# A change to a kernel

A Trainium2 kernel in raw Bass. Each change is traced through the code before it is run; then its result is given, and at the end why.

## The inputs

From the reference program:

~~~python
kernel_name = 'mk_metaformer_d1_conv_nchw256_0f2dba'
_drawn_inputs = setup_inputs
def setup_inputs(seed: int = 0):
    np.random.seed(seed)
    _w = jnp.asarray
    def _rec_inputs():
        import jax
        import jax.numpy as jnp
        _gk = jax.random.key(seed)
        x = -0.0009896 + 1 * jax.random.normal(jax.random.fold_in(_gk, 1), (2, 256, 56, 56), jnp.float32)
        return x
    x = _rec_inputs()
    def _L0_conv_setup():
        import jax, jax.numpy as jnp
        import numpy as np
        K = 7
        NH = 8
        def _window_start(L, k):
            i = jnp.arange(L)
            return jnp.clip(i - k // 2, 0, L - k)
        key = jax.random.key(seed)
        ks = jax.random.split(key, 5)
        B, C, H, W = (2, 256, 56, 56)
        return {'x': jax.random.normal(ks[0], (B, C, H, W), dtype=jnp.float32), 'w_qkv': jax.random.normal(ks[1], (3 * C, C), dtype=jnp.float32) * 0.02, 'b_qkv': jnp.zeros((3 * C,), dtype=jnp.float32), 'rpb': jax.random.normal(ks[2], (NH, 2 * K - 1, 2 * K - 1), dtype=jnp.float32) * 0.02, 'w_proj': jax.random.normal(ks[3], (C, C), dtype=jnp.float32) * 0.02, 'b_proj': jnp.zeros((C,), dtype=jnp.float32)}
    _L0_conv_all = _L0_conv_setup()
    _L0_conv_in = {k: v for k, v in _L0_conv_all.items() if k in ('w_qkv', 'b_qkv', 'rpb', 'w_proj', 'b_proj', )}
    del _L0_conv_all
    def _L0_ffn_setup():
        import jax, jax.numpy as jnp
        import numpy as np
        TOP_K = 2
        key = jax.random.key(seed)
        ks = jax.random.split(key, 4)
        B, L, D, H, E = (8, 4096, 256, 1024, 8)
        s = 0.02
        return {'x': jax.random.normal(ks[0], (B, L, D), jnp.float32), 'Wg': jax.random.normal(ks[1], (D, E), jnp.float32) * s, 'bg': jnp.zeros((E,), jnp.float32), 'W1': jax.random.normal(ks[2], (E, D, H), jnp.float32) * s, 'b1': jnp.zeros((E, H), jnp.float32), 'W2': jax.random.normal(ks[3], (E, H, D), jnp.float32) * s, 'b2': jnp.zeros((E, D), jnp.float32)}
    _L0_ffn_all = _L0_ffn_setup()
    _L0_ffn_in = {k: v for k, v in _L0_ffn_all.items() if k in ('Wg', 'bg', 'W1', 'b1', 'W2', 'b2', )}
    del _L0_ffn_all
    return {
        "x": x,
        "L0_conv_w_qkv": _L0_conv_in["w_qkv"],
        "L0_conv_b_qkv": _L0_conv_in["b_qkv"],
        "L0_conv_rpb": _L0_conv_in["rpb"],
        "L0_conv_w_proj": _L0_conv_in["w_proj"],
        "L0_conv_b_proj": _L0_conv_in["b_proj"],
        "L0_ffn_Wg": _L0_ffn_in["Wg"],
        "L0_ffn_bg": _L0_ffn_in["bg"],
        "L0_ffn_W1": _L0_ffn_in["W1"],
        "L0_ffn_b1": _L0_ffn_in["b1"],
        "L0_ffn_W2": _L0_ffn_in["W2"],
        "L0_ffn_b2": _L0_ffn_in["b2"],
    }
def setup_inputs(seed=0):
    import zlib
    import numpy as np
    out = dict(_drawn_inputs(seed))
    spreads = {'L0_conv_b_qkv': (0.0, 0.1),
     'L0_conv_b_proj': (0.0, 0.1),
     'L0_ffn_bg': (0.0, 0.1),
     'L0_ffn_b1': (0.0, 0.307),
     'L0_ffn_b2': (0.0, 0.1)}
    factors = {'L0_conv_w_qkv': 3.096, 'L0_conv_rpb': 28.237}
    for name, (base, spread) in spreads.items():
        noise = np.random.default_rng([zlib.crc32(name.encode()), seed]).standard_normal(out[name].shape)
        drawn = base * np.exp(spread * noise) if base else spread * noise
        out[name] = jnp.asarray(drawn.astype(out[name].dtype))
    for name, factor in factors.items():
        out[name] = (out[name] * factor).astype(out[name].dtype)
    return out
~~~

## The kernel

This version passes the check below. Parts that the changes do not touch are left out, as marked.

~~~python
import math
import concourse.bass as bass
from concourse import mybir
from contextlib import ExitStack
F32 = mybir.dt.float32
F16 = mybir.dt.float16
BF16 = mybir.dt.bfloat16
I32 = mybir.dt.int32
U32 = mybir.dt.uint32
ALU = mybir.AluOpType
ACT = mybir.ActivationFunctionType
AX = mybir.AxisListType
B, C, H, W = 2, 256, 56, 56
TOKENS = B * H * W
KC = C // 128
NH, HD, WIN = 8, 32, 7
HALF = WIN // 2
QR, QC = 8, 8
TQ = QR * QC
QT = 112
HP = NH // 2
VW = 4 * HD + 2
VROW = HP * VW
KR, KCOL = QR + WIN - 1, QC + WIN - 1
KEYS = KR * KCOL
BANDS = H // QR
COLS = W // QC
BAND = QR * W
GROUPS = TOKENS // BAND
TPG = BAND // QT
TILES = TOKENS // QT
KC_ROWS = KR // 2
CK = KC_ROWS * KCOL
MODC = 24
NEG = -30000.0
BIAS_R, BIAS_C = KR + HALF * 2, KCOL + HALF * 2
PAD_R, PAD_C = BIAS_R + QR - 1, BIAS_C + QC - 1
RPB = 2 * WIN - 1
E, FH = 8, 1024
HC = FH // 128
ST = 256
CHOICES = 2 * TOKENS
NT = (CHOICES + E * (ST - 1)) // ST
SLOTS = NT * ST
CAP = TOKENS + ST
SPARE = 8 * ST
ROWS = E * CAP + SPARE
TAIL = C
ROW = TAIL + 1 + 2 * E
GPS, XS_RING = 4, 4
STEPS_C = (TOKENS // 128 + GPS - 1) // GPS
LAST_G = TOKENS // 128 - GPS * (STEPS_C - 1)
WSCALE = 64.0
EW = KC * FH
WCH = EW // 2
MAXT = (TOKENS + ST - 1) // ST
def row_offset(r):
    return 0 if r == 0 else (-2 * HALF if r == BANDS - 1 else -HALF)
def key_col(t):
    return min(max(QC * t - HALF, 0), W - KCOL)
def stage_a(nc, x, wqkv, bqk, brow, rpb, w1, ident, rpb_pad, rpb_cols, qk_hi, qk_lo, v_rows, bias, w1s):
    with ExitStack() as c:
        def sb(name, shape, dt):
            return c.enter_context(nc.sbuf_tensor(name, shape, dt))
        def sem(name):
            return c.enter_context(nc.semaphore(name))
        id_a = sb("a_ident", [128, 128], F32)
        w_f = sb("a_w", [128, KC, 3 * C], F32)
        w_hi = sb("a_w_hi", [128, KC, 3 * C], F16)
        w_lo = sb("a_w_lo", [128, KC, 3 * C], F16)
        b_qk = sb("a_b_qk", [128, 4], F32)
        b_f = sb("a_b_f", [128, 2 * C], F32)
        b_part = sb("a_b_part", [128, 2 * C], BF16)
        b_rows = sb("a_b_rows", [128, 2 * C], BF16)
        even = sb("a_even", [128, BAND], BF16)
        eps = sb("a_eps", [QT, 1], F32)
        xg = sb("a_x", [QT, 2, TPG, C], F32)
        xn = sb("a_xn", [QT, 2, TPG, C], F32)
        st6 = sb("a_st6", [QT, 2, TPG, 6], F32)
        st2 = sb("a_st2", [QT, 2, TPG, 2], F32)
        sd = sb("a_sd", [QT, 2, TPG], F32)
        rs = sb("a_rs", [QT, 2, TPG], F32)
        xt_hi = sb("a_xt_hi", [128, 2, KC, BAND], F16)
        xt_lo = sb("a_xt_lo", [128, 2, KC, BAND], F16)
        o_hi = sb("a_o_hi", [128, 2, 4, BAND], F16)
        o_lo = sb("a_o_lo", [128, 2, 4, BAND], F16)
        v_sb = sb("a_v", [QT, 2, TPG * HP, VW], F16)
        w1_in = sb("a_w1_in", [128, 2, WCH], F32)
        pad = sb("a_pad", [NH, PAD_R, PAD_C], F32)
        ps_t = c.enter_context(nc.psum_tensor("a_ps_t", [128, KC, 512], F32))
        ps_q = c.enter_context(nc.psum_tensor("a_ps_q", [128, 4, 512], F32))
        ps_v = c.enter_context(nc.psum_tensor("a_ps_v", [128, 2, 512], F32))
        consts = sem("a_consts")
        ident_in = sem("a_ident_in")
        scaled = sem("a_scaled")
        w_ok = sem("a_w_ok")
        x_in = [sem(f"a_x_in{i}") for i in range(2)]
        x_used = sem("a_x_used")
# ... lines 99 to 105 stand in the diff
        q_ok = sem("a_q_ok")
        qh_ok = sem("a_qh_ok")
        qk_out = sem("a_qk_out")
        v_ok = sem("a_v_ok")
        vh_ok = sem("a_vh_ok")
        vl_ok = sem("a_vl_ok")
        v_free = sem("a_v_free")
        v_out = sem("a_v_out")
        b_step = sem("a_b_step")
        even_ok = sem("a_even_ok")
        w1_ld = [sem(f"a_w1_ld{i}") for i in range(2)]
        w1_hi = sem("a_w1_hi")
        w1_free = sem("a_w1_free")
        stored_hi = [sem(f"a_stored_hi{i}") for i in range(2)]
        stored_lo = [sem(f"a_stored_lo{i}") for i in range(2)]
        stored_v = [sem(f"a_stored_v{i}") for i in range(2)]
        pad_step = sem("a_pad_step")
        pad_in = sem("a_pad_in")
        def chunk(ps, m):
            return ps[:, m, 0:BAND].rearrange("p (r t w) -> p r w t", r=QR, t=COLS) if m < 2 else ps[:, m, 0:BAND]
        def kept(buf, s, m):
            return buf[:, s, m, :].rearrange("p (r w t) -> p r w t", r=QR, t=COLS) if m < 2 else buf[:, s, m, :]
        def v_part(s, b, n):
            return v_sb[:, s, 2 * b * HP:2 * (b + 1) * HP, n * (2 * HD + 2):n * (2 * HD + 2) + 2 * HD]
        def v_sum(b):
            return ps_v[0:QT, b, :].rearrange("p (a d) -> p a d", d=2 * HD)
        def w1_part(n, e, s):
            return w1s[:, bass.ds(e, 1), n, s * WCH:(s + 1) * WCH].rearrange("p a n -> p (a n)")
        with nc.Block() as block:
            @block.sync
            def _(sp):
                def load(s, tok):
                    sp.dma_start(xg[:, s], x[bass.ds(tok, BAND), :].rearrange("(t p) c -> p t c", p=QT)
                                 ).then_inc(x_in[s], 16)
# ... lines 140 to 150 stand in the diff
                    sp.wait_ge(qk_out, s + 1)
                    sp.dma_start(qk_hi[:, :, bass.ds(tok, BAND)], o_hi[:, s]).then_inc(stored_hi[s], 16)
                    sp.dma_start(qk_lo[:, :, bass.ds(tok, BAND)], o_lo[:, s]).then_inc(stored_lo[s], 16)
                    sp.wait_ge(v_out, s + 1)
                    sp.dma_start(v_rows[bass.ds(tok, BAND), :].rearrange("(t p) c -> p t c", p=QT),
                                 v_sb[:, s].rearrange("p (t h) d -> p t (h d)", t=TPG)).then_inc(stored_v[s], 16)
                load(0, 0)
                sp.dma_start(id_a[:, :], ident).then_inc(ident_in, 16)
                sp.dma_start(w_f[:, :, :], wqkv).then_inc(consts, 16)
                sp.dma_start(b_qk[:, :], bqk).then_inc(consts, 16)
                sp.dma_start(b_f[:, :], brow.to_broadcast([128, 2 * C])).then_inc(consts, 16)
# ... lines 162 to 185 stand in the diff
                dve.memset(eps[:, :], 1e-6)
                dve.sem_inc(stored_lo[0], 16)
                dve.sem_inc(stored_lo[1], 16)
                dve.sem_inc(v_free, 1)
                def normalise(s):
                    dve.wait_ge(x_in[s], 16)
                    dve.sem_inc(x_in[s], -16)
                    for t in range(TPG):
                        last = dve.bn_stats(st6[:, s, t, :], xg[:, s, t, :])
                    last.then_inc(stat, 1)
                    dve.wait_ge(stat, 1)
                    for t in range(TPG):
                        last = dve.bn_aggr(st2[:, s, t, :], st6[:, s, t, :])
                    last.then_inc(var_ok, 1)
                def scale(s):
                    dve.wait_ge(sd_ok, 1)
                    dve.sem_inc(sd_ok, -1)
                    dve.reciprocal(rs[:, s, :], sd[:, s, :]).then_inc(stat, 1)
                    dve.wait_ge(stat, 2)
                    dve.sem_inc(stat, -2)
# ... lines 206 to 219 stand in the diff
                        dve.wait_ge(qh_ok, m + 1)
                        if m < 2:
                            low = dve.tensor_tensor(kept(o_lo, s, m), chunk(ps_q, m), kept(o_hi, s, m), ALU.subtract)
# ... lines 223 to 231 stand in the diff
                    if not last:
                        low_half(1 - s)
                    for b in range(2):
                        dve.wait_ge(vh_ok, b + 1)
                        dve.tensor_tensor(v_part(s, b, 1), v_sum(b), v_part(s, b, 0), ALU.subtract).then_inc(vl_ok, 1)
                    dve.sem_inc(vh_ok, -2)
                    dve.wait_ge(vl_ok, 2)
                    dve.sem_inc(vl_ok, -2)
                    dve.sem_inc(v_out, 1)
                    dve.sem_inc(v_free, 1)
                def link(ins, n):
                    ins.then_inc(b_step, 1)
                    dve.wait_ge(b_step, n)
                def bias_rows():
                    link(dve.tensor_scalar(b_f[:, 0:C], b_f[:, 0:C], HD ** -0.5, None, ALU.mult), 1)
                    dve.memset(b_rows[96:128, :], 0.0)
                    dve.memset(even[:, :], 1.0 / 32)
                    for n in range(3):
                        link(dve.tensor_copy(b_part[:, :], b_f[:, :]), 2 * n + 2)
                        last = dve.tensor_copy(b_rows[32 * n:32 * n + 32, :], b_part[32 * n:32 * n + 32, :])
                        if n < 2:
# ... lines 253 to 273 stand in the diff
            def _(act):
                for s in range(2):
                    act.sem_inc(stored_hi[s], 16)
                    act.sem_inc(stored_v[s], 16)
                def roots(s):
                    act.wait_ge(var_ok, 1)
                    act.sem_inc(var_ok, -1)
                    act.activation(sd[:, s, :], st2[:, s, :, 1], ACT.Sqrt, bias=eps[:, :]).then_inc(sd_ok, 1)
                def high_half(s):
                    act.wait_ge(t_ok, 1)
                    act.sem_inc(t_ok, -1)
                    act.copy(xt_hi[:, s], ps_t[:, :, 0:BAND]).then_inc(hi_ok, 1)
                def w1_high(s, e):
                    act.wait_ge(w1_ld[s], 16)
                    act.sem_inc(w1_ld[s], -16)
# ... lines 289 to 297 stand in the diff
                        act.wait_ge(q_ok, m + 1)
                        if m < 2:
                            act.copy(kept(o_hi, s, m), chunk(ps_q, m)).then_inc(qh_ok, 1)
                        else:
                            act.activation(kept(o_hi, s, m), chunk(ps_q, m), ACT.Identity,
                                           bias=b_qk[:, m:m + 1]).then_inc(qh_ok, 1)
                    act.sem_inc(q_ok, -4)
                    if not last:
                        high_half(1 - s)
                    w1_high(s, e)
                    act.wait_ge(stored_v[s], 16)
                    act.sem_inc(stored_v[s], -16)
                    for b in range(2):
                        act.wait_ge(v_ok, b + 1)
                        act.copy(v_part(s, b, 0), v_sum(b)).then_inc(vh_ok, 1)
# ... lines 313 to 318 stand in the diff
                    w1_scaled(s)
# ... lines 320 to 328 stand in the diff
            @block.gpsimd
            def _(pool):
                def split_w1(s, e):
                    pool.wait_ge(w1_hi, 1)
                    pool.sem_inc(w1_hi, -1)
                    pool.tensor_tensor(w1_part(1, e, s), w1_in[:, s], w1_part(0, e, s), ALU.subtract).then_inc(w1_free, 1)
                pool.memset(pad[:, :, :], 0.0).then_inc(pad_step, 1)
                pool.wait_ge(pad_step, 1)
                pool.dma_start(pad[:, QR - 1:QR - 1 + RPB, QC - 1:QC - 1 + RPB], rpb).then_inc(pad_in, 16)
                pool.wait_ge(pad_in, 16)
                pool.dma_start(rpb_pad, pad[:, :, :]).then_inc(pad_in, 16)
                pool.wait_ge(pad_in, 32)
                for j in range(QC):
                    pool.dma_start(rpb_cols[j], rpb_pad[:, :, QC - 1 - j:QC - 1 - j + BIAS_C]).then_inc(pad_in, 16)
                for s in range(2):
                    split_w1(s, 0)
                pool.wait_ge(pad_in, 32 + 16 * QC)
                for i in range(QR):
                    for h in range(2):
                        pool.dma_start(bias[h * TQ + i * QC:h * TQ + (i + 1) * QC],
                                       rpb_cols[:, h * HP:(h + 1) * HP, QR - 1 - i:QR - 1 - i + BIAS_R, :]
                                       ).then_inc(pad_in, 16)
                with pool.Fori(0, GROUPS // 2) as i:
                    for s in range(2):
                        split_w1(s, i + 1)
                pool.wait_ge(pad_in, 32 + 16 * QC + 32 * QR)
            @block.tensor
            def _(pe):
# ... lines 357 to 364 stand in the diff
                                                id_a[0:QT, 0:QT])
                    last.then_inc(t_ok, 1)
                def step(s, last):
                    pe.wait_ge(xt_ok, 1)
                    pe.sem_inc(xt_ok, -1)
                    for m in range(4):
                        if m < 2:
                            pe.matmul(ps_q[:, m, 0:BAND], b_rows[:, m * 128:(m + 1) * 128], even[:, :], start=True, stop=False)
                        for n in range(3 * KC):
                            (w, xx), k = parts[n % 3], n // 3
                            mm = pe.matmul(ps_q[:, m, 0:BAND], w[:, k, m * 128:(m + 1) * 128], xx[:, s, k, :],
                                           start=n == 0 and m >= 2, stop=n == 3 * KC - 1)
                        mm.then_inc(q_ok, 1)
                    if not last:
                        transposes(1 - s)
                    pe.wait_ge(v_free, 1)
                    pe.sem_inc(v_free, -1)
                    for t in range(TPG):
                        out = ps_v[0:QT, t // 2, (t % 2) * C:(t % 2 + 1) * C]
                        pe.matmul(out, even[:, 0:QT], b_rows[:, C:2 * C], start=True, stop=False)
                        for n in range(3 * KC):
                            (w, xx), k = parts[n % 3], n // 3
                            mm = pe.matmul(out, xx[:, s, k, t * QT:(t + 1) * QT], w[:, k, 2 * C:3 * C],
                                           start=False, stop=n == 3 * KC - 1)
                        if t % 2:
                            mm.then_inc(v_ok, 1)
                transposes(0)
                pe.wait_ge(w_ok, 1)
                pe.wait_ge(even_ok, 1)
                with pe.Fori(0, GROUPS // 2 - 1):
                    for s in range(2):
                        step(s, False)
                step(0, False)
                step(1, True)
def stage_b(nc, qk_hi, qk_lo, v_rows, bias, q_mask, k_mask, ident16, attn):
    with ExitStack() as c:
        def sb(name, shape, dt):
            return c.enter_context(nc.sbuf_tensor(name, shape, dt))
        def sem(name):
            return c.enter_context(nc.semaphore(name))
        K2 = 2 * KEYS
        LANES = 2 * TQ
        PVW = 2 * HD + 2
        id_b = sb("b_ident", [128, 128], F16)
        q_st1 = sb("b_q1", [128, 2, HP, 2, BAND], F16)
        q_st2 = sb("b_q2", [96, 2, HP, 2, BAND], F16)
        k_st1 = sb("b_k1", [128, 2, HP, KR * W], F16)
        k_st2 = sb("b_k2", [96, 2, HP, KR * W], F16)
        v_st = sb("b_v", [CK, COLS, 2, VROW], F16)
        s_sb = sb("b_s", [LANES, 4, K2], F32)
        p16 = sb("b_p16", [LANES, 4, 2 * K2 + 32], F16)
        pt_sb = sb("b_pt", [CK, 4, 8, LANES], F16)
        neg_max = sb("b_neg_max", [LANES, 4, 2], F32)
        inv = sb("b_inv", [LANES, 2, HP], F32)
        o_sb = sb("b_o", [LANES, COLS, HP, HD], F32)
        ps_s = c.enter_context(nc.psum_tensor("b_ps_s", [128, 4, 512], F32))
        ps_p = c.enter_context(nc.psum_tensor("b_ps_p", [128, 2, 1024], F16))
        ps_o = c.enter_context(nc.psum_tensor("b_ps_o", [128, 2, 512], F32))
        ident_in = sem("b_ident_in")
        q_mask_in = sem("b_q_mask_in")
        band_in = [sem(f"b_band_in{i}") for i in range(2)]
        v_in = [sem(f"b_v_in{i}") for i in range(COLS)]
        clear = sem("b_clear")
        q_clear = sem("b_q_clear")
        s_ok = sem("b_s_ok")
        m_ok = sem("b_m_ok")
        p_ok = sem("b_p_ok")
        hi_ok = sem("b_hi_ok")
        lo_ok = sem("b_lo_ok")
        t_ok = sem("b_t_ok")
        pt_ok = sem("b_pt_ok")
        o_ok = sem("b_o_ok")
        norm = sem("b_norm")
        scaled = sem("b_scaled")
        o_free = sem("b_o_free")
        o_out = sem("b_o_out")
        v_free = sem("b_v_free")
        qk_used = sem("b_qk_used")
        stored = [sem(f"b_stored{i}") for i in range(COLS)]
        grid = attn.rearrange("(b h w) c -> b h w c", b=B, h=H)
# ... lines 445 to 455 left out
        with nc.Block() as block:
            @block.sync
            def _(sp):
# ... lines 459 to 468 left out
                def load_q(s, r, rows):
                    for dst, row, h, src in rows:
                        sp.dma_start(dst[row:row + 32, s, :, h, :],
                                     src[:, h, bass.ds(s * H * W + r * BAND, BAND)].rearrange("(h d) n -> d h n", d=HD)
# ... lines 473 to 513 left out
                for s in range(2):
                    sp.dma_start(q_st2[64:96, s].rearrange("p a h n -> p (a h) n"),
                                 q_mask.rearrange("p (a n) -> p a n", a=1).to_broadcast([32, 2 * HP, BAND])
# ... lines 517 to 598 left out
            def _(dve):
                dve.memset(q_st1[:, :, :, :, :].rearrange("p s a h n -> p (s a h n)").bitcast(F32), 0.0).then_inc(q_clear, 1)
                dve.memset(p16[:, :, :].rearrange("p a n -> p (a n)").bitcast(F32), 0.0).then_inc(clear, 1)
                def bias_and_max(j, u, off):
# ... lines 603 to 605 left out
                    dve.tensor_tensor_reduce(
                        out=s_sb[:, j % 4, u * KEYS:(u + 1) * KEYS].rearrange("p (r w) -> p r w", w=KCOL),
                        in0=ps_s[:, j % 4, u * KEYS:(u + 1) * KEYS].rearrange("p (r w) -> p r w", w=KCOL),
                        in1=bias[:, hp, y:y + KR, xx:xx + KCOL], scale=-1.0, scalar=3.0e38, op0=ALU.add, op1=ALU.min,
# ... lines 610 to 612 left out
                def pair(off, first, last):
                    used = {q: 0 for q in (p_ok, o_ok, norm, scaled)}
# ... lines 615 to 623 left out
                    def invert(n):
                        take(o_ok)
                        dve.reciprocal(inv[:, n % 2, :], heads(n)[:, :, 2 * HD]).then_inc(norm, 1)
                    def normalise(n):
                        dve.wait_ge(stored[n % COLS], 32)
                        dve.sem_inc(stored[n % COLS], -32)
                        take(norm)
                        for h in range(2):
                            lanes = slice(h * TQ, (h + 1) * TQ)
                            done = dve.tensor_tensor(
                                o_sb[lanes, n % COLS], heads(n)[lanes, :, h * HD:(h + 1) * HD],
                                inv[lanes, n % 2, :].rearrange("p (a b) -> p a b", b=1).to_broadcast([TQ, HP, HD]),
                                ALU.mult)
                        done.then_inc(scaled, 1)
                    def release():
                        take(scaled)
# ... lines 640 to 642 left out
                    for k in range(STEPS + (FREE_LAG + 1 if last else 0)):
# ... lines 644 to 654 left out
                        if n is not None:
                            normalise(n)
# ... lines 657 to 666 left out
            def _(act):
                def exponential(j, u):
                    act.wait_ge(m_ok, 2 * j + u + 1)
                    p = s_sb[:, j % 4, u * KEYS:(u + 1) * KEYS]
                    act.activation(p, p, ACT.Exp, bias=neg_max[:, j % 4, u:u + 1], scale=-1.0).then_inc(p_ok, 1)
# ... lines 672 to 701 left out
            def _(pool):
                pool.memset(q_st2[:, :, :, :, :].rearrange("p s a h n -> p (s a h n)").bitcast(F32), 0.0).then_inc(q_clear, 1)
                def pair(first, last):
                    used = 0
                    for k in range(STEPS + (CAST_LAG if last else 0)):
                        j = earlier(k, CAST_LAG, first)
                        if j is not None and j < STEPS:
                            used += 1
                            pool.wait_ge(hi_ok, used)
                            pool.tensor_tensor(p16[:, j % 4, K2:2 * K2], s_sb[:, j % 4, :], p16[:, j % 4, 0:K2],
                                               ALU.subtract).then_inc(lo_ok, 1)
# ... lines 713 to 717 left out
def stage_c(nc, x, attn, wproj, bproj, wg, bg, ident, w2, consts, tri, tok_no, tiles, b1, b2, ident16, x1_out, slots_dram,
            spare, carry, w2s, keep):
    with ExitStack() as c:
        def sb(name, shape, dt):
            return c.enter_context(nc.sbuf_tensor(name, shape, dt))
        def sem(name):
            return c.enter_context(nc.semaphore(name))
# ... lines 725 to 732 left out
        eps = sb("c_eps", [128, 1], F32)
# ... lines 734 to 744 left out
        st2 = sb("c_st2", [128, 2, GPS, 2], F32)
        sd = sb("c_sd", [128, 2, GPS], F32)
        rs = sb("c_rs", [128, 2, GPS], F32)
# ... lines 748 to 792 left out
        var_ok = sem("c_var_ok")
        sd_ok = sem("c_sd_ok")
        ab_ok = sem("c_ab_ok")
        xn_ok = sem("c_xn_ok")
# ... lines 797 to 823 left out
        with nc.Block() as block:
# ... lines 825 to 880 left out
            def _(pe):
# ... lines 882 to 901 left out
                def turn_xn(i):
                    pe.wait_ge(xn_ok, i + 1)
# ... lines 904 to 944 left out
            def _(act):
# ... lines 946 to 950 left out
                def roots(i):
                    act.wait_ge(var_ok, i + 1)
                    n = groups(i)
                    act.activation(sd[:, i % 2, 0:n], st2[:, i % 2, 0:n, 1], ACT.Sqrt, bias=eps[:, :]).then_inc(sd_ok, 1)
                def normalise(i):
                    act.wait_ge(ab_ok, i + 1)
                    if i >= 2:
                        act.wait_ge(lo_ok, i - 1)
                    for g in range(groups(i)):
                        last = act.activation(xn[:, i % 2, g, :], x1[:, i % 2, g, :], ACT.Identity,
                                              bias=shift[:, i % 2, g:g + 1], scale=rs[:, i % 2, g:g + 1])
                    last.then_inc(xn_ok, 1)
                def high_half(i):
# ... lines 964 to 966 left out
                    act.wait_ge(xn_ok, i + 1)
# ... lines 968 to 972 left out
                def high_w2(p):
                    act.wait_ge(w2_ld[p % 2], 16 * (p // 2 + 1))
                    act.activation(w2_part(0, p), w_in[:, p % 2], ACT.Copy, scale=WSCALE).then_inc(w2_hi, 1)
                take_attention(0)
                take_attention(1)
                for i in range(STEPS_C):
                    roots(i)
                    high_w2(parts[i][0])
                    normalise(i)
# ... lines 982 to 1005 left out
            def _(dve):
# ... lines 1007 to 1011 left out
                def bias_rows():
# ... lines 1013 to 1015 left out
                    dve.memset(eps[:, :], 1e-5)
                    dve.memset(hot[:, :, :, :].rearrange("p s b e -> p (s b e)").bitcast(F32), 0.0)
                    for n in range(3):
                        link(dve.tensor_copy(b_part[:, :], b_f[:, :]))
                        dve.tensor_copy(b_rows[32 * n:32 * n + 32, :], b_part[32 * n:32 * n + 32, :])
                        if n < 2:
                            link(dve.tensor_tensor(b_f[:, :], b_f[:, :], b_part[:, :], ALU.subtract))
                    dve.wait_ge(k_in, 80)
                    dve.tensor_copy(carry[:, :], base).then_inc(ready, 1)
                def residual(i):
                    s, n = i % 2, groups(i)
                    dve.wait_ge(x_in[s], 16 * (i // 2 + 1))
                    if i >= 2:
                        dve.wait_ge(st_x1[s], 16 * (i // 2))
                        dve.wait_ge(xn_ok, i - 1)
# ... lines 1031 to 1040 left out
                    for g in range(n):
                        last = dve.bn_aggr(st2[:, s, g, :], st6[:, g, :])
                    last.then_inc(var_ok, 1)
                def scales(i):
                    s, n = i % 2, groups(i)
                    dve.wait_ge(sd_ok, i + 1)
                    link(dve.reciprocal(rs[:, s, 0:n], sd[:, s, 0:n]))
                    dve.scalar_tensor_tensor(shift[:, s, 0:n], st2[:, s, 0:n, 0], -1.0, rs[:, s, 0:n], ALU.mult, ALU.mult
# ... lines 1049 to 1079 left out
                def low_half(i):
                    r, n = i % XS_RING, groups(i)
                    dve.wait_ge(hi_ok, i + 1)
                    dve.tensor_tensor(xs16[:, r, 0:n, C:2 * C], xn[:, i % 2, 0:n], xs16[:, r, 0:n, 0:C], ALU.subtract
                                      ).then_inc(lo_ok, 1)
                def low_w2(p):
                    dve.wait_ge(w2_hi, p + 1)
                    dve.scalar_tensor_tensor(w2_part(1, p), w_in[:, p % 2], WSCALE, w2_part(0, p), ALU.mult, ALU.subtract
                                             ).then_inc(w2_free, 1)
                def tables():
# ... lines 1090 to 1093 left out
                    link(dve.tensor_tensor(cnt[:, :], carry[0:1, :], at_expert[:, 0:E], ALU.subtract))
# ... lines 1095 to 1105 left out
                    link(dve.tensor_tensor(jump[:, :], first[:, 1:E + 1], first[:, 0:E], ALU.subtract))
# ... lines 1107 to 1141 left out
def stage_e(nc, slots_dram, out, w1s, w2s, keep):
    with ExitStack() as c:
        def sb(name, shape, dt):
            return c.enter_context(nc.sbuf_tensor(name, shape, dt))
        def sem(name):
            return c.enter_context(nc.semaphore(name))
# ... lines 1148 to 1184 left out
        with nc.Block() as block:
            @block.sync
            def _(sp):
                def load(j, n):
                    row = sp.value_load(row_no[0:1, bass.ds(n, 1)], min_val=0, max_val=ROWS - ST)
                    sp.dma_start(xg[:, j], slots_dram[bass.ds(row, ST), :].rearrange("(h p) c -> p h c", p=128)
                                 ).then_inc(xg_in[j], 16)
                for j in range(U):
                    load(j, j)
                with sp.Fori(0, NT // U - 1) as i:
                    for j in range(U):
                        sp.wait_ge(xg_free, 1)
                        sp.sem_inc(xg_free, -1)
                        load(j, U * (i + 1) + j)
# ... lines 1199 to 1310 left out
            def _(act):
                with act.Fori(0, NT // 2) as i:
                    for j in range(2):
                        e = act.value_load(tile_expert[0:1, bass.ds(2 * i + j, 1)], min_val=0, max_val=E - 1)
                        for hc in range(HC):
                            act.wait_ge(h_ok, j * HC + hc + 1)
                            act.activation(gf[:, hc % 4, :], ps_h[:, hc % 4, 0:ST], ACT.Gelu,
                                           bias=b1_sb[:, bass.ds(e * HC + hc, 1)], scale=1.0 / WSCALE).then_inc(g_ok, 1)
                    act.sem_inc(h_ok, -2 * HC)
            @block.vector
            def _(dve):
                def take_x(m, n):
# ... lines 1323 to 1328 left out
                    for h in range(2):
                        last = dve.tensor_scalar(gap[:, j, h, :], xg_f[:, j, h, TAIL + 1 + E:TAIL + 3 + E],
                                                 xg_f[:, j, h, bass.ds(e + (TAIL + 1), 1)], 80.0, ALU.subtract, ALU.min)
                    last.then_inc(gap_ok, 1)
                def split(s):
                    for hc in range(HC):
# ... lines 1335 to 1337 left out
                        dve.tensor_tensor(g_lo[:, s, hc, :], gf[:, hc % 4, :], g_hi[:, s, hc, :], ALU.subtract
# ... lines 1339 to 1373 left out
def masks():
# ... lines 1375 to 1389 left out
    return q.reshape(32, QR, COLS, QC).transpose(0, 1, 3, 2).reshape(32, BAND), k.reshape(3, 32, KR * W)
def program(nc, t, out):
# ... lines 1392 to 1400 left out
    with ExitStack() as c:
        w1s = c.enter_context(nc.sbuf_tensor("w1s", [128, E, 2, EW], F16))
        with nc.sbuf_tensor("bias", [2 * TQ, HP, BIAS_R, BIAS_C], F32) as bias:
            stage_a(nc, t["x"], t["wqkv"], t["bqk"], t["brow"], t["rpb"], t["w1"], t["ident"], rpb_pad, rpb_cols,
                    qk_hi, qk_lo, v_rows, bias, w1s)
            stage_b(nc, qk_hi, qk_lo, v_rows, bias, t["q_mask"], t["k_mask"], t["ident16"], attn)
# ... lines 1407 to 1455 left out
~~~

## The check

Each version is built for the chip and then run in the instruction-level simulator with its race detector on. The run must end, and the outputs must be finite and agree with the reference within bounds. A version can fail by a data race, a semaphore race, a deadlock, NaN or inf, wrong values, a read of memory that it has not written, or a refusal by the build. The simulator fills memory that was never written with NaN and refuses most reads of bytes that still belong to an earlier tile.

## Change 1, to the kernel above

~~~diff
--- before.py
+++ after.py
@@ -99,7 +99,7 @@
         stat = sem("a_stat")
         var_ok = sem("a_var_ok")
         sd_ok = sem("a_sd_ok")
-        xn_ok = sem("a_xn_ok")
+        xn_ok = [sem(f"a_xn_ok{i}") for i in range(2)]
         t_ok = sem("a_t_ok")
         hi_ok = sem("a_hi_ok")
         xt_ok = sem("a_xt_ok")
@@ -140,11 +140,10 @@
                 def load_w1(s, e):
                     sp.dma_start(w1_in[:, s], w1[:, bass.ds(e, 1), s * WCH:(s + 1) * WCH
                                                  ].rearrange("p a n -> p (a n)")).then_inc(w1_ld[s], 16)
-                def step(s, tok, e, left):
-                    if left >= 1:
+                def step(s, tok, e, more):
+                    if more:
                         sp.wait_ge(x_used, s + 1)
-                    if left >= 3:
-                        load(1 - s, tok + 3 * BAND)
+                        load(s, tok + 4 * BAND)
                     sp.wait_ge(w1_free, s + 1)
                     if e is not None:
                         load_w1(s, e)
@@ -162,24 +161,25 @@
                 load(1, BAND)
                 for s in range(2):
                     load_w1(s, 0)
-                sp.wait_ge(x_used, 1)
-                sp.sem_inc(x_used, -1)
-                load(0, 2 * BAND)
+                for s in range(2):
+                    sp.wait_ge(x_used, s + 1)
+                    load(s, (2 + s) * BAND)
+                sp.sem_inc(x_used, -2)
                 for s in range(2):
                     sp.wait_ge(w1_free, s + 1)
                     load_w1(s, 1)
                 sp.sem_inc(w1_free, -2)
                 with sp.Fori(0, GROUPS // 2 - 2) as i:
                     for s in range(2):
-                        step(s, (2 * i + s) * BAND, i + 2, 3)
+                        step(s, (2 * i + s) * BAND, i + 2, True)
                     for q in (x_used, w1_free, qk_out, v_out):
                         sp.sem_inc(q, -2)
-                step(0, (GROUPS - 4) * BAND, E - 1, 3)
-                step(1, (GROUPS - 3) * BAND, E - 1, 2)
-                for q in (x_used, w1_free, qk_out, v_out):
+                step(0, (GROUPS - 4) * BAND, E - 1, False)
+                step(1, (GROUPS - 3) * BAND, E - 1, False)
+                for q in (w1_free, qk_out, v_out):
                     sp.sem_inc(q, -2)
-                step(0, (GROUPS - 2) * BAND, None, 1)
-                step(1, (GROUPS - 1) * BAND, None, 0)
+                step(0, (GROUPS - 2) * BAND, None, False)
+                step(1, (GROUPS - 1) * BAND, None, False)
             @block.vector
             def _(dve):
                 dve.memset(v_sb[:, :, :, 2 * HD:2 * HD + 2], 1.0)
@@ -206,14 +206,14 @@
                     for t in range(TPG):
                         last = dve.tensor_scalar(xn[:, s, t, :], xg[:, s, t, :], st2[:, s, t, 0:1], rs[:, s, t:t + 1],
                                                  ALU.subtract, ALU.mult)
-                    last.then_inc(xn_ok, 1)
+                    last.then_inc(xn_ok[s], 1)
                 def low_half(s):
                     dve.wait_ge(hi_ok, 1)
                     dve.sem_inc(hi_ok, -1)
                     dve.tensor_tensor(xt_lo[:, s], ps_t[:, :, 0:BAND], xt_hi[:, s], ALU.subtract).then_inc(xt_ok, 1)
-                def step(s, last):
-                    if not last:
-                        normalise(1 - s)
+                def step(s, ahead, last):
+                    if ahead:
+                        normalise(s)
                     dve.wait_ge(stored_lo[s], 16)
                     dve.sem_inc(stored_lo[s], -16)
                     for m in range(4):
@@ -223,9 +223,9 @@
                         else:
                             low = dve.scalar_tensor_tensor(kept(o_lo, s, m), chunk(ps_q, m), b_qk[:, m:m + 1],
                                                            kept(o_hi, s, m), ALU.add, ALU.subtract)
-                        if m == 0 and not last:
-                            scale(1 - s)
-                        if m == 1 and not last:
+                        if m == 0 and ahead:
+                            scale(s)
+                        if m == 1 and ahead:
                             low.then_inc(x_used, 1)
                     low.then_inc(qk_out, 1)
                     dve.sem_inc(qh_ok, -4)
@@ -253,21 +253,24 @@
                             link(dve.tensor_tensor(b_f[:, :], b_f[:, :], b_part[:, :], ALU.subtract), 2 * n + 3)
                     last.then_inc(even_ok, 1)
                 normalise(0)
+                normalise(1)
                 dve.wait_ge(consts, 48)
                 dve.tensor_scalar(w_f[:, :, 0:C], w_f[:, :, 0:C], HD ** -0.5, None, ALU.mult).then_inc(scaled, 1)
                 scale(0)
+                scale(1)
                 dve.wait_ge(scaled, 1)
                 dve.tensor_copy(w_hi[:, 0], w_f[:, 0]).then_inc(x_used, 1)
-                dve.tensor_copy(w_hi[:, 1], w_f[:, 1]).then_inc(scaled, 1)
+                dve.tensor_copy(w_hi[:, 1], w_f[:, 1]).then_inc(x_used, 1)
+                dve.sem_inc(scaled, 1)
                 dve.wait_ge(scaled, 2)
                 dve.tensor_tensor(w_lo[:, :, :], w_f[:, :, :], w_hi[:, :, :], ALU.subtract).then_inc(w_ok, 1)
                 low_half(0)
                 bias_rows()
                 with dve.Fori(0, GROUPS // 2 - 1):
                     for s in range(2):
-                        step(s, False)
-                step(0, False)
-                step(1, True)
+                        step(s, True, False)
+                step(0, False, False)
+                step(1, False, True)
                 for s in range(2):
                     dve.wait_ge(stored_lo[s], 16)
             @block.scalar
@@ -289,9 +292,9 @@
                     act.activation(w1_part(0, e, s), w1_in[:, s], ACT.Copy, scale=WSCALE)
                 def w1_scaled(s):
                     act.activation(w1_in[:, s], w1_in[:, s], ACT.Copy, scale=WSCALE).then_inc(w1_hi, 1)
-                def step(s, e, last):
-                    if not last:
-                        roots(1 - s)
+                def step(s, e, ahead, last):
+                    if ahead:
+                        roots(s)
                     act.wait_ge(stored_hi[s], 16)
                     act.sem_inc(stored_hi[s], -16)
                     for m in range(4):
@@ -313,6 +316,7 @@
                     act.sem_inc(v_ok, -2)
                     w1_scaled(s)
                 roots(0)
+                roots(1)
                 high_half(0)
                 for s in range(2):
                     w1_high(s, 0)
@@ -320,9 +324,9 @@
                 act.wait_ge(consts, 48)
                 with act.Fori(0, GROUPS // 2 - 1) as i:
                     for s in range(2):
-                        step(s, i + 1, False)
-                step(0, E - 1, False)
-                step(1, E - 1, True)
+                        step(s, i + 1, True, False)
+                step(0, E - 1, False, False)
+                step(1, E - 1, False, True)
                 for s in range(2):
                     act.wait_ge(stored_hi[s], 16)
                     act.wait_ge(stored_v[s], 16)
@@ -357,8 +361,8 @@
                 pe.wait_ge(ident_in, 16)
                 parts = ((w_hi, xt_hi), (w_hi, xt_lo), (w_lo, xt_hi))
                 def transposes(s):
-                    pe.wait_ge(xn_ok, 1)
-                    pe.sem_inc(xn_ok, -1)
+                    pe.wait_ge(xn_ok[s], 1)
+                    pe.sem_inc(xn_ok[s], -1)
                     for k in range(KC):
                         for t in range(TPG):
                             last = pe.transpose(ps_t[:, k, t * QT:(t + 1) * QT], xn[:, s, t, k * 128:(k + 1) * 128],
~~~

### Trace

1. The hunks, in order.
   - Semaphores: `xn_ok` becomes two, one per slot.
   - SP `step`: `left` becomes `more`, and the load becomes `load(s, tok + 4 * BAND)`.
   - SP prologue and tail: both slots of `xg` are reloaded after `x_used` 1 and 2, followed by one decrement of 2. The tail stops using `x_used`.
   - DVE `scale` and `step`: the increment goes to `xn_ok[s]`, and step g normalises slot s (group g+2) instead of slot 1-s.
   - DVE prologue: `normalise(1)` follows `normalise(0)` and `scale(1)` follows `scale(0)`. The second `w_hi` copy now increments `x_used`, and a bare `dve.sem_inc(scaled, 1)` is added.
   - ACT: `roots(s)` two groups ahead, `roots(1)` in the prologue.
   - PE: waits and decrements use `xn_ok[s]`.

2. Does the SP load sequence cover every group? GROUPS = 6272/448 = 14. The prologue loads 0, 1, then 2, 3. The Fori runs 5 trips: trip 0 loads 4 and 5, trip 2 loads 8 and 9, trip 4 has tok = 8 and 9 bands and loads 12 and 13. The last load ends at 14*448 = 6272, inside `x`.

3. `x_used` counts: DVE gives 2 in the prologue and 12 in the loop, and SP takes off 2 + 10 = 12. Two remain with no later waiter in stage A. Loop step 0 normalises group 2, loaded on `x_used` 1, and step 1 uses group 3, loaded on 2. A DVE step g needs group g+2, whose load asks only for earlier DVE work. No cycle appears here.

4. Can `scale(s)` overwrite `xn[:, s]` before PE has transposed group g? `scale(s)` sits after `dve.wait_ge(qh_ok, 1)` of step g. That comes from ACT's copy after `q_ok` 1 of PE step g, and PE transposes group g in step g-1 (group 0 in the prologue). Matmuls complete in program order by the Trainium skill's tensor engine page, so this access is ordered. For g = 11, slot 1, the same chain holds. In steps 12 and 13 `ahead` is False, so nothing is written.

5. `xn_ok[s]`: prologue `scale(0)` and `scale(1)` set each to 1. PE drops slot 0 before its first step and slot 1 in step 0. The group 2 increment follows PE's `q_ok` of step 0, hence follows the slot 0 decrement. One increment is outstanding per slot.

6. Next `stat`, which the diff does not rename. `normalise(s)` has `last.then_inc(stat, 1)` and `dve.wait_ge(stat, 1)`; `scale(s)` has the reciprocal with `.then_inc(stat, 1)`, `dve.wait_ge(stat, 2)`, `dve.sem_inc(stat, -2)`. In the old prologue `normalise(0)` took stat 0 to 1, `scale(0)` took it to 2, then back to 0. Each wait required the producer just before it.

7. The new prologue by hand. `normalise(0)`: bn_stats brings stat to 1, the wait of 1 passes, and bn_aggr writes st2 slot 0. `normalise(1)`: stat is already 1 on entry, since nothing decrements it. Four bn_stats write `st6[:, 1, 0..3, :]`, and the last will bring stat to 2 on completion. `dve.wait_ge(stat, 1)` is true from the older increment, so the bn_aggr instructions reading `st6[:, 1, ...]` have no wait on those bn_stats.

8. Does same-engine order close that? The intervening wait on `x_in[1]` precedes the bn_stats, so it cannot. The vector engine page of the Trainium skill says that the drain does not make a same-engine read-after-write safe and that a completion semaphore is needed. An intervening op removed the stale read in its measurements, and bn_aggr t=3 has such ops between. That is an observed timing effect, not a semaphore edge, and the wait in the code exists to give the edge. This pair remains unordered.

9. `scale(0)`: stat enters at 2 (once the bn_stats finish). The reciprocal writing `rs[:, 0, :]` will bring it to 3, but `dve.wait_ge(stat, 2)` is already met. The next engine instruction is `tensor_scalar(xn[:, 0, 0, :], ..., st2[:, 0, 0, 0:1], rs[:, 0, 0:1], ...)`, which takes the just-written rs as a per-partition scalar. This is exactly the adjacent producer and scalar operand that the vector page reports stale in every trial. No semaphore orders it.

10. `sem_inc(stat, -2)` then leaves 1, the reciprocal of `scale(1)` makes 2, and its wait of 2 needs that completion. It ends at 0. From loop step 0 onward normalise and scale alternate again, so the steady state is clean. The fault is confined to the prologue, yet is taken on every run.

11. The copy of the weights: `scaled` reaches 1 by the w_f scaling. Formerly `w_hi[:, 1]` completion gave 2. Now that completion goes to `x_used`, and `dve.sem_inc(scaled, 1)` raises scaled to 2. No wait stands between copy and increment. The PSUM page of the Trainium skill counts semaphore ops as sequencer instructions and says they wait only for dispatch, not completion, of prior work. So `tensor_tensor(w_lo, w_f, w_hi, ...)` can start with `w_hi[:, 1]` unfinished: a second adjacent read-after-write without an edge, on SBUF.

12. ACT side: `var_ok` and `sd_ok` can now each hold 2. `roots(0)` needs the first bn_aggr completion; after its decrement, `roots(1)` needs the second. The increments come in order from one engine, so each wait still covers its own data. The reciprocals likewise follow `sd_ok` correctly. Only `stat` and `scaled` lose their meaning.

13. Weighing. Deadlock, bounds and space find no support: no new SBUF or PSUM tensor, all counts reachable. `stat` is also a wait met by an older increment, with its decrement unordered against the reciprocal's completion. What follows first in program order is an access to st6 slot 1, then rs slot 0, then w_hi, each a write and read that nothing orders. The forecast is a data race in the DVE prologue, beginning with bn_stats to bn_aggr on `st6[:, 1]`.

Verdict before the run: it fails with a data race (chance of passing: 8 in 100).

### Result

The version failed with a data race.

~~~text
RaceCondition: Single-core race (core 0)
READ(a_st6) without proper synchronization with prior op WRITE(a_st6) which is DVE instruction #11, but this READ is only synchronized with DVE instructions through #6.
Prior Instruction I-190 : DVE BNStats out=[dt.float32@a_st6_set+24:[[48, 112], [1, 6]]] in=[dt.float32@a_x_set+1024:[[2048, 112], [1, 256]]] 
Current Instruction I-195 : DVE BNStatsAggregate wait:S[a_stat]>=1 out=[dt.float32@a_st2_set+8:[[16, 112], [1, 2]]] in=[dt.float32@a_st6_set+24:[[48, 112], [1, 6]]] 
~~~

## Trying a fix

Step 7 found it: the READ of `a_st6` at offset 24 waits for `a_stat` >= 1, synchronised only through DVE #6, while the WRITE is #11. Steps 9 and 11 name the siblings, `rs` and `w_hi`. A repair needs one count per slot and a completion increment of `scaled`.

~~~diff
--- before.py
+++ after.py
@@ -97,5 +97,5 @@
         x_in = [sem(f"a_x_in{i}") for i in range(2)]
         x_used = sem("a_x_used")
-        stat = sem("a_stat")
+        stat = [sem(f"a_stat{i}") for i in range(2)]
         var_ok = sem("a_var_ok")
         sd_ok = sem("a_sd_ok")
@@ -193,6 +193,6 @@
                     for t in range(TPG):
                         last = dve.bn_stats(st6[:, s, t, :], xg[:, s, t, :])
-                    last.then_inc(stat, 1)
-                    dve.wait_ge(stat, 1)
+                    last.then_inc(stat[s], 1)
+                    dve.wait_ge(stat[s], 1)
                     for t in range(TPG):
                         last = dve.bn_aggr(st2[:, s, t, :], st6[:, s, t, :])
@@ -201,7 +201,7 @@
                     dve.wait_ge(sd_ok, 1)
                     dve.sem_inc(sd_ok, -1)
-                    dve.reciprocal(rs[:, s, :], sd[:, s, :]).then_inc(stat, 1)
-                    dve.wait_ge(stat, 2)
-                    dve.sem_inc(stat, -2)
+                    dve.reciprocal(rs[:, s, :], sd[:, s, :]).then_inc(stat[s], 1)
+                    dve.wait_ge(stat[s], 2)
+                    dve.sem_inc(stat[s], -2)
                     for t in range(TPG):
                         last = dve.tensor_scalar(xn[:, s, t, :], xg[:, s, t, :], st2[:, s, t, 0:1], rs[:, s, t:t + 1],
@@ -261,7 +261,7 @@
                 dve.wait_ge(scaled, 1)
                 dve.tensor_copy(w_hi[:, 0], w_f[:, 0]).then_inc(x_used, 1)
-                dve.tensor_copy(w_hi[:, 1], w_f[:, 1]).then_inc(x_used, 1)
-                dve.sem_inc(scaled, 1)
+                dve.tensor_copy(w_hi[:, 1], w_f[:, 1]).then_inc(scaled, 1)
                 dve.wait_ge(scaled, 2)
+                dve.sem_inc(x_used, 1)
                 dve.tensor_tensor(w_lo[:, :, :], w_f[:, :, :], w_hi[:, :, :], ALU.subtract).then_inc(w_ok, 1)
                 low_half(0)
~~~

Each `stat[s]` now goes 0, 1, 2, 0, so both waits need the completion just before them. `scaled` reaches 2 only when the second `w_hi` copy completes, and the later bare increment of `x_used` follows all reads of `xg` by `scale(1)`. One semaphore is added. The remaining risk is a hidden race over `var_ok`, `sd_ok` or `x_used`, which now run two ahead; their increments come in engine order, so a pass is likely. Chance of passing: 86 in 100.

The patched version passed the check.

The pass confirms the patch as a whole. No run took the `stat` or the `scaled` hunk alone, so the `w_hi` hunk is not proven needed, and the patched version was not run on a chip. The patch cures the fault and keeps the two-slot prologue, giving up one more semaphore. Running `normalise(0)`, `scale(0)`, `normalise(1)`, `scale(1)` on one counter would be another mend for `stat`, at the cost of that overlap.

## Why change 1 failed

By the vector page that step 8 names, the drain does not make a same-engine read-after-write safe. By the code and the message, the wait must not be met before the writer has completed; the increment may be the writer's own or that of a later compute instruction on its engine, as with the last of the four `bn_stats`. Before the change each `scale` took `stat` back to 0 before the next `normalise`, so one counter was enough.

On a chip the reported pair has three `bn_stats` between writer and reader, and the vector page says one intervening op removed the stale read. The same lost count also strips the adjacent reciprocal to `tensor_scalar` pair in `scale(0)`, where the page measured every element stale. So harm on a chip is likely; not run.

The trace in hindsight. The forecast of the trace was right, and step 7 decided it.

The `x_used` count in step 3 recounts: 2 + 12 given, 2 + 10 taken. Step 3 is wrong that a load asks only for earlier DVE work: in SP's order the loads from group 4 on also stand behind `sp.wait_ge(w1_free, s + 1)`, a count that Pool raises after ACT's work. No cycle comes of it, as the patched version ran to its end.

The result settles the question of step 8: ops in between give no ordering in the checker. The second and third faults, steps 9 and 11, were not reported by any run. The patched version has neither: `dve.wait_ge(stat[s], 2)` again needs the reciprocal, and the `w_hi[:, 1]` copy again raises `scaled` on its completion. Its pass does not show that either would have been reported, so both rest on the reading in those steps.

To carry over. When a pipeline is run one slot further ahead, replay each shared counter through the new prologue and check that no wait can be met before its own producer has completed, including on counters the diff leaves unrenamed. A bare `sem_inc` stands for an instruction's completion only when a wait for that completion or an explicit drain comes before it.
